# A change to a kernel

A Trainium2 kernel in raw Bass. Each change is traced through the code before it is run; then its result is given, and at the end why.

## The inputs

From the reference program:

~~~python
kernel_name = 'mk_flamingo_gated_d1_seqx_r8_256cd6'
~~~

The reference program's inputs, by name, type and shape:

~~~text
x: float32 [8, 256, 128]
ctx_512: float32 [8, 256, 64]
g_xattn: float32 [1]
g_ffn: float32 [1]
L0_xattn_Wk: float32 [128, 128]
L0_xattn_bk: float32 [128]
L0_xattn_Wq: float32 [128, 128]
L0_xattn_bq: float32 [128]
L0_xattn_Wv: float32 [128, 128]
L0_xattn_bv: float32 [128]
L0_xattn_Wck: float32 [64, 128]
L0_xattn_bck: float32 [128]
L0_xattn_Wcq: float32 [128, 128]
L0_xattn_bcq: float32 [128]
L0_xattn_Wcv: float32 [64, 128]
L0_xattn_bcv: float32 [128]
L0_xattn_Wp: float32 [128, 128]
L0_xattn_bp: float32 [128]
L0_ffn_w1: float32 [8, 512, 128]
L0_ffn_w2: float32 [8, 128, 256]
L0_ffn_router_w: float32 [8, 128]
~~~

## The kernel

This version passes the check below. Parts that the changes do not touch are left out, as marked.

~~~python
from contextlib import ExitStack
import concourse.bass as bass
from concourse import mybir
F32 = mybir.dt.float32
F32R = mybir.dt.float32r
BF16 = mybir.dt.bfloat16
ALU = mybir.AluOpType
ACT = mybir.ActivationFunctionType
AX_X = mybir.AxisListType.X
P = 128
NB, T, C = 8, 256, 128
CC = 64
H, D = 16, 8
QT = T // P
NTILE = NB * QT
STEPS = 8
GH = 4
QUAD = P // GH
SCALE = float(D) ** -0.5
MASKED = -1e30
BF16_ONES = 0x3F803F80
EPS = 1e-5
NP = 3
PART_ROWS = NP * D
ROWS = 96
MROWS = ROWS + 3
Q, K, QC, KC = range(4)
NE, INTER, TOPK = 8, 256, 2
CHUNK = 512
NTOK = NB * T
NCHUNK = NTOK // CHUNK
CT = CHUNK // P
IT = INTER // P
WCOLS = 2 * INTER + IT * C
def gated_attention_experts(nc, x, ctx_in, gates, wqk, wck, bqk, wv, wcv, wp, bvp, w12t, rwt, ones_in, scratch, out):
    with ExitStack() as es, ExitStack() as stacks:
        def kept(name, shape, dt=F32):
            return es.enter_context(nc.sbuf_tensor(name, shape, dt))
        def sb(name, shape, dt=F32):
            return es.enter_context(nc.sbuf_tensor(name, shape, dt))
        def stack_sb(name, shape, dt):
            return stacks.enter_context(nc.sbuf_tensor(name, shape, dt))
        def sem(name):
            return es.enter_context(nc.semaphore(name))
        x_all = kept("x_all", [P, NTILE, C])
        tgate = kept("tgate", [P, 2])
        ident = kept("ident", [P, P])
# ... lines 48 to 104 left out
        earlier = sb("earlier", [P, NE, NE])
# ... lines 106 to 116 left out
        y_hi = sb("y_hi", [P, 2, IT, CHUNK], F32R)
        y_lo = sb("y_lo", [P, 2, IT, CHUNK], F32R)
        out_t = sb("out_t", [P, CHUNK])
        psum = es.enter_context(nc.psum_tensor("psum", [P, 8, 512], F32))
# ... lines 121 to 126 left out
        bank_gate = [psum[:, k, :] for k in range(IT)]
        bank_up = [psum[:, IT + k, :] for k in range(IT)]
        bank_comb = [psum[:, 7, :], psum[:, 4, :]]
        bank_out = psum[:, 5, :]
        bank_turn = psum[:, 6, :]
        x_in, qk_in, w_in, rest_in = sem("x_in"), sem("qk_in"), sem("w_in"), sem("rest_in")
        ctx_loaded = [sem("ctx_loaded0"), sem("ctx_loaded1")]
# ... lines 134 to 170 left out
        comb_spread, divided = sem("comb_spread"), sem("divided")
        gate_ready, gate_read = sem("gate_ready"), sem("gate_read")
        up_ready, up_read = sem("up_ready"), sem("up_read")
        y_ready, y_rounded, y_split = sem("y_ready"), sem("y_rounded"), sem("y_split")
        gated_done = sem("gated_done")
        down_done = sem("down_done")
        out_copied, out_turned, out_added, stored = (
            sem("out_copied"), sem("out_turned"), sem("out_added"), sem("stored"))
        ROUTE = 12
        NORM = 2 * CT + 1 + CT
        def group(s):
            return s % 2, GH * (s // 2)
        LEAD, TURN = 3, 2
        FRONT_SLOTS = [(1, 0), (1, 1), (1, 3), (2, 1), (2, 3), (3, 1), (3, 3)]
        def tail_bank(b, r=3):
            return bank_turn if isinstance(b, int) and b == NB - 1 and r == 3 else bank_t
        def front_bank(b, item):
            if isinstance(b, int) and b == 0:
                return [bank_f, bank_f, bank_o, bank_t, bank_a[0], bank_a[1], bank_b[0]][item]
            return bank_f
        def pe_turn_x(pe, pc):
            pe.wait_ge(norm_step, NORM * (pc + 1))
            if not isinstance(pc, int) or pc == 1:
                pe.wait_ge(x1_step, 2 * NB)
            if not isinstance(pc, int) or pc > 0:
                pe.wait_ge(out_added, pc)
                pe.wait_ge(comb_copied, pc)
            for t in range(CT):
                mm = nc.tensor.transpose(bank_turn[:, P * t:P * (t + 1)], xn2[:, t, :], ident[:, :])
            mm.then_inc(x_turned, 1)
        def pe_route(pe, pc):
            pe.wait_ge(x_copied, pc + 1)
            for t in range(CT):
                mm = nc.tensor.matmul(bank_turn[:, NE * t:NE * (t + 1)], x_t[:, P * t:P * (t + 1)], rw_sb[:, :],
                                      start=True, stop=True)
            mm.then_inc(routed, 1)
        def pe_turn_comb(pe, pc):
            pe.wait_ge(comb_step, 2 * pc + 2)
            pe.nop(nofuse=True)
            for t in range(CT):
                mm = nc.tensor.transpose(bank_turn.bitcast(BF16)[0:3 * NE, P * t:P * (t + 1)],
                                         combparts[:, t, :, :].rearrange("p c e -> p (c e)"), identb[:, :])
            mm.then_inc(comb_turned, 1)
        def pe_turn_sum(pe, c):
            pe.wait_ge(out_copied, c + 2)
            if not isinstance(c, int) or c < NCHUNK - 1:
                pe.wait_ge(comb_copied, c + 2)
            for t in range(CT):
                mm = nc.tensor.transpose(bank_turn[:, P * t:P * (t + 1)], out_t[:, P * t:P * (t + 1)], ident[:, :])
            mm.then_inc(out_turned, 1)
        def pe_down(pe, c, e, k):
            n = (c * NE + e) * IT + k
            pe.wait_ge(y_rounded, n + 1)
            if e == 0 and k == 0:
                pe.wait_ge(out_copied, c + 1)
            col = 2 * INTER + C * k
            for i, (w, yy) in enumerate(((w_hi, y_hi), (w_lo, y_hi), (w_hi, y_lo))):
                if i == 2:
                    pe.wait_ge(y_split, n + 5)
                mm = nc.tensor.matmul(bank_out, w[:, e, col:col + C], yy[:, e % 2, k, :],
                                      start=e + k + i == 0, stop=e == NE - 1 and k == IT - 1 and i == 2)
            mm.then_inc(down_done, 1)
        DOWN_LAG = 2 * IT - 1
        def pe_chunk(pe, c, first=False, last=False):
            tok = bass.ds(c * CHUNK, CHUNK)
            pe.wait_ge(x_split, c + 1)
            def up(e, k):
                n = (c * NE + e) * IT + k
                for bank, col, read, ready in ((bank_gate[k], P * k, gate_read, gate_ready),
                                               (bank_up[k], INTER + P * k, up_read, up_ready)):
                    if first and e == 0:
                        pe.wait_ge(maxed if read is gate_read else exped, NB * STEPS * GH)
                    pe.wait_ge(read, n + 1)
                    for i, (w, xx) in enumerate(((w_hi, x_hi), (w_hi, x_lo), (w_lo, x_hi))):
                        mm = nc.tensor.matmul(bank, w[:, e, col:col + P], xx[:, tok], start=i == 0, stop=i == 2)
                    mm.then_inc(ready, 1)
            for e in range(NE):
                for k in range(IT):
                    up(e, k)
                    if k == 0:
                        if first and e == 0:
                            pe.wait_ge(consts, 6)
                            pe.wait_ge(m_copied, NB * STEPS)
                        if first and e == 1:
                            pe.wait_ge(o_copied, NB * 4)
                        if e == 0:
                            pe.wait_ge(comb_copied, c + 1)
                        if not (first and e < 2):
                            pe.wait_ge(y_ready, (c * NE + e - 1) * IT)
                        pe.nop(nofuse=True)
                        nc.tensor.matmul(bank_comb[e % 2], pick[:, e, :], comb_t[:, tok], start=True, stop=True)\
                            .then_inc(comb_spread, 1)
                    if first and (e, k) == (0, 0):
                        pe_turn_out(pe, NB - 1, 3)
                    if first and (e, k) == (0, 1):
                        pe_turn_y(pe, NB - 1)
                    if first and (e, k) == (1, 0):
                        pe_project(pe, NB - 1)
                    if first and (e, k) == (1, 1):
                        pe.wait_ge(normed, 3 * (4 * NB - 1))
                    due = IT * e + k - DOWN_LAG
                    if due >= 0:
                        pe_down(pe, c, due // IT, due % IT)
                    elif not first:
                        pe_down(pe, c - 1, NE + due // IT, due % IT)
                    if (e, k) == (1, 1) and not first:
                        pe_turn_sum(pe, c - 1)
# ... lines 278 to 284 left out
        def dve_norm_chunk(dve, pc, piece):
            if piece == 0:
                for t in range(CT):
                    nc.vector.bn_stats(stats2[:, t, :], x_all[:, CT * pc + t, :]).then_inc(norm_step, 1)
            elif piece == 1:
                dve.wait_ge(norm_step, NORM * pc + CT)
# ... lines 291 to 294 left out
                nc.vector.tensor_scalar(vareps2[:, :], meanvar2[:, :, 1], EPS, None, ALU.add)\
                    .then_inc(norm_step, 1)
            else:
                if piece == 2:
                    dve.wait_ge(rooted2, pc + 1)
                    if not isinstance(pc, int) or pc > 0:
                        dve.wait_ge(x_turned, pc)
                for t in range(2 * piece - 4, 2 * piece - 2):
                    nc.vector.tensor_scalar(xn2[:, t, :], x_all[:, CT * pc + t, :], meanvar2[:, t, 0:1],
                                            rstd2[:, t:t + 1], ALU.subtract, ALU.mult).then_inc(norm_step, 1)
        def dve_copy_x(dve, pc):
            dve.wait_ge(x_rounded, pc + 1)
            if not isinstance(pc, int) or pc > 0:
                dve.wait_ge(routed, pc)
                dve.wait_ge(x_split, pc)
            nc.vector.tensor_copy(x_t[:, :], bank_turn).then_inc(x_copied, 1)
        def dve_route(dve, pc, piece):
            step = ROUTE * pc
            r = bank_turn[:, 0:CT * NE].rearrange("p (t e) -> p t e", e=NE)
            other = prob[:, :, :].unsqueeze(2).to_broadcast([P, CT, NE, NE])
            own = prob[:, :, :].unsqueeze(3).to_broadcast([P, CT, NE, NE])
            if piece == 0:
# ... lines 317 to 319 left out
                nc.vector.scalar_tensor_tensor(out=logit[:, :, :], in0=r, scalar=1.0,
                                               in1=top[:, :].unsqueeze(2).to_broadcast([P, CT, NE]),
                                               op0=ALU.subtract, op1=ALU.subtract).then_inc(shifted_logits, 1)
            elif piece == 1:
                dve.wait_ge(expo_done, 2 * pc + 2)
                if not (isinstance(pc, int) and pc == 0):
                    nc.vector.reciprocal(silu_pos[:, :, :], silu_pos[:, :, :]).then_inc(divided, 1)
                    dve.wait_ge(divided, 2 * pc - 1)
# ... lines 328 to 337 left out
            elif piece == 2:
                dve.wait_ge(route_step, step + 4)
                if isinstance(pc, int) and pc == 0:
                    dve.wait_ge(consts, 2)
                nc.vector.tensor_tensor(above[:, :, :, :], other, own, ALU.is_gt).then_inc(route_step, 1)
# ... lines 343 to 357 left out
            elif piece == 4:
                dve.wait_ge(route_step, step + 10)
                if not isinstance(pc, int) or pc > 0:
                    dve.wait_ge(comb_turned, pc)
                nc.vector.tensor_copy(combparts[:, :, 0, :], comb[:, :, :]).then_inc(route_step, 1)
                dve.wait_ge(route_step, step + 11)
                nc.vector.tensor_tensor(combres[:, :, :], comb[:, :, :], combparts[:, :, 0, :], ALU.subtract)\
                    .then_inc(route_step, 1)
                dve.wait_ge(route_step, step + 12)
                nc.vector.tensor_copy(combparts[:, :, 1, :], combres[:, :, :]).then_inc(comb_step, 1)
                dve.wait_ge(comb_step, 2 * pc + 1)
                nc.vector.tensor_tensor(combparts[:, :, 2, :], combres[:, :, :], combparts[:, :, 1, :],
                                        ALU.subtract).then_inc(comb_step, 1)
            else:
                dve.wait_ge(comb_turned, pc + 1)
                nc.vector.tensor_copy(comb_t[:, bass.ds(pc * CHUNK, CHUNK)],
                                      bank_turn.bitcast(BF16)[0:3 * NE, 0:CHUNK]).then_inc(comb_copied, 1)
        def dve_add_sum(dve, c):
            dve.wait_ge(out_turned, c + 2)
            for t in range(CT):
                op = nc.vector.scalar_tensor_tensor(out=x_all[:, CT * c + t, :],
                                                    in0=bank_turn[:, P * t:P * (t + 1)],
                                                    scalar=tgate[:, 1:2], in1=x_all[:, CT * c + t, :],
                                                    op0=ALU.mult, op1=ALU.add)
            op.then_inc(out_added, 1)
        PREPARE = {(0, 0): (dve_norm_chunk, 0), (0, 1): (dve_norm_chunk, 1), (1, 1): (dve_norm_chunk, 2), (2, 1): (dve_norm_chunk, 3), (3, 1): (dve_copy_x,), (4, 1): (dve_route, 0), (5, 0): (dve_route, 1), (5, 1): (dve_route, 2), (6, 0): (dve_route, 3), (6, 1): (dve_route, 4), (7, 1): (dve_route, 5)}
        def dve_chunk(dve, c, first=False, last=False):
            for e in range(NE):
                for k in range(IT):
                    n = (c * NE + e) * IT + k
                    if first and (e, k) == (1, 0):
                        dve_residual(dve, NB - 1)
                    dve.wait_ge(up_ready, n + 1)
                    dve.wait_ge(gate_read, n + 3)
                    nc.vector.tensor_tensor(gated[:, k, :], silu[:, k, :], bank_up[k], ALU.mult)\
                        .then_inc(up_read, 1)
                    dve.wait_ge(up_read, n + 3)
                    dve.wait_ge(comb_spread, c * NE + e + 1)
                    dve.wait_ge(y_split, n + 1)
                    nc.vector.tensor_tensor(y[:, e % 2, k, :], gated[:, k, :], bank_comb[e % 2], ALU.mult)\
                        .then_inc(y_ready, 1)
                    if (e, k) == (2, 0) and not first:
                        dve_add_sum(dve, c - 1)
                    if not last and (e, k) in PREPARE:
                        step, *piece = PREPARE[e, k]
                        step(dve, c + 1, *piece)
        def act_round_x(act, pc):
            act.wait_ge(x_turned, pc + 1)
            nc.scalar.copy(x_hi[:, bass.ds(pc * CHUNK, CHUNK)], bank_turn).then_inc(x_rounded, 1)
        def act_exp_logits(act, pc):
            act.wait_ge(shifted_logits, pc + 1)
            if isinstance(pc, int) and pc == 0:
                nc.scalar.activation(expo[:, :, :], logit[:, :, :], ACT.Exp).then_inc(expo_done, 2)
            else:
                nc.scalar.activation(silu_neg[:, :, :], logit[:, :, :], ACT.Silu).then_inc(expo_done, 1)
                nc.scalar.activation(silu_pos[:, :, :], logit[:, :, :], ACT.Silu, scale=-1.0).then_inc(expo_done, 1)
        def act_copy_sum(act, c):
            act.wait_ge(down_done, 4 + NE * IT * (c + 1))
            act.wait_ge(out_turned, c + 1)
            nc.scalar.copy(out_t[:, :], bank_out).then_inc(out_copied, 1)
        def act_chunk(act, c, first=False, last=False):
            def round_y(e, k):
                n = (c * NE + e) * IT + k
                act.wait_ge(y_ready, n + 1)
                act.wait_ge(down_done, n + 1)
                nc.scalar.copy(y_hi[:, e % 2, k, :], y[:, e % 2, k, :]).then_inc(y_rounded, 1)
            for e in range(NE):
                for k in range(IT):
                    n = (c * NE + e) * IT + k
                    act.wait_ge(gate_ready, n + 1)
                    act.wait_ge(up_read, n + 1)
                    nc.scalar.activation(silu[:, k, :], bank_gate[k], ACT.Silu).then_inc(gate_read, 1)
                    if first and (e, k) == (0, 1):
                        act_copy_y(act, NB - 1)
                    if k == 1:
                        round_y(e, 0)
                    elif e > 0:
                        round_y(e - 1, 1)
                    if (e, k) == (1, 0) and not first:
                        act_copy_sum(act, c - 1)
                    if not last and (e, k) == (3, 1):
                        act_round_x(act, c + 1)
                    if not last and (e, k) == (5, 0):
                        act_exp_logits(act, c + 1)
            round_y(NE - 1, 1)
        def pool_root_experts(pool, pc):
            pool.wait_ge(norm_step, NORM * pc + 2 * CT + 1)
            nc.gpsimd.tensor_tensor(rstd2[:, :], vareps2[:, :], minus_half[:, :], ALU.pow).then_inc(rooted2, 1)
        def pool_split_x(pool, pc):
            pool.wait_ge(x_rounded, pc + 1)
            pool.wait_ge(x_copied, pc + 1)
            nc.gpsimd.tensor_tensor(x_lo[:, bass.ds(pc * CHUNK, CHUNK)], x_t[:, :],
                                    x_hi[:, bass.ds(pc * CHUNK, CHUNK)].bitcast(F32), ALU.subtract)\
                .then_inc(x_split, 1)
        def pool_chunk(pool, c, first=False, last=False):
            for e in range(NE):
                for k in range(IT):
                    n = (c * NE + e) * IT + k
                    pool.wait_ge(y_rounded, n + 1)
                    pool.wait_ge(down_done, n + 1)
                    nc.gpsimd.tensor_tensor(y_lo[:, e % 2, k, :], y[:, e % 2, k, :],
                                            y_hi[:, e % 2, k, :].bitcast(F32), ALU.subtract).then_inc(y_split, 1)
                    if not last and (e, k) == (0, 1):
                        pool_root_experts(pool, c + 1)
                    if not last and (e, k) == (4, 0):
                        pool_split_x(pool, c + 1)
        def chunks(eng, run):
            run(eng, 0, first=True)
            with eng.Fori(1, NCHUNK - 1) as c:
                run(eng, c)
            run(eng, NCHUNK - 1, last=True)
        def pe_scores(pe, b, par, s):
            attn, h0 = group(s)
            for j in range(GH):
                if s == attn and j == 0:
                    pe.wait_ge(stacked[QC if attn else Q], 16 * NP * (b + 1))
                    pe.wait_ge(stacked[KC if attn else K], 16 * (b + 1))
                yield
                u = (b * STEPS + s) * GH + j
                if not (isinstance(u, int) and u < 2):
                    pe.wait_ge(maxed, u - 1)
                q = qstack[par][0:ROWS, attn, h0 + j, :]
                k = kstack[par][0:ROWS, attn, h0 + j, :]
                a = bank_a[j % 2]
                if attn == 0:
                    nc.tensor.matmul(a[:, 0:P], q[:, 0:P], k[:, 0:P], start=True, stop=False)
                    nc.tensor.matmul(a[:, 0:P], identb[:, :], mask_qk[:, :], start=False, stop=True)
                    nc.tensor.matmul(a[:, P:P + T], q[:, P:T], k[:, :], start=True, stop=True)
                    mm = nc.tensor.matmul(a[:, T:T + P], identb[:, :], mask_qk[:, :], start=False, stop=True,
                                          skip_group_check=True)
                else:
                    nc.tensor.matmul(a[:, 0:T], q[:, 0:P], k[:, :], start=True, stop=True)
                    mm = nc.tensor.matmul(a[:, T:2 * T], q[:, P:T], k[:, :], start=True, stop=True)
                mm.then_inc(scored, 1)
                yield
        def pe_shifted(pe, b, par, s):
            attn, h0 = group(s)
            for j in range(GH):
                if j == 0:
                    pe.wait_ge(m_placed[s % 2], 16 * (b * 4 + s // 2 + 1))
                u = (b * STEPS + s) * GH + j
                if not (isinstance(u, int) and u < 2):
                    pe.wait_ge(exped, u - 1)
                q = qstack[par][0:MROWS, attn, h0 + j, :]
                k = kstack[par][0:MROWS, attn, h0 + j, :]
                s_b = bank_b[j % 2]
                if attn == 0:
                    nc.tensor.matmul(s_b[:, 0:T], k[:, 0:P], q[:, :], start=True, stop=True)
                    mm = nc.tensor.matmul(s_b[:, T:T + P], k[:, P:T], q[:, P:T], start=True, stop=True)
                else:
                    nc.tensor.matmul(s_b[:, 0:T], k[:, 0:P], q[:, :], start=True, stop=True)
                    mm = nc.tensor.matmul(s_b[:, T:2 * T], k[:, P:T], q[:, :], start=True, stop=True)
                mm.then_inc(shifted, 1)
                yield
        def pe_weigh(pe, b, par, s):
            attn, h0 = group(s)
            g = b * STEPS + s
            if attn == 0:
                pe.wait_ge(cleared, GH * (b * 4 + s // 2 + 1))
            else:
                pe.wait_ge(exped, GH * (g + 1))
            if s == 0:
                pe.wait_ge(front_dve, 6 * (b + 1))
            if attn == 0 and not (isinstance(g, int) and g == 0):
                pe.wait_ge(o_copied, b * 4 + s // 2)
            for key_tile in range(QT):
                for j in range(GH):
                    first = key_tile == 0
                    skip = P if attn == 0 and not first else 0
                    pr = probs[:, GH * (s % 2) + j, T * key_tile:T * (key_tile + 1) - skip]
                    mm = nc.tensor.matmul(bank_o[QUAD * j:QUAD * (j + 1), T * attn + skip:T * (attn + 1)],
                                          vext[:, par, attn, key_tile, h0 + j, :], pr, start=first,
                                          stop=True, skip_group_check=True)
                if not first:
                    mm.then_inc(weighed, 1)
                yield
        def pe_turn_max(pe, b, s):
            g = b * STEPS + s
            pe.wait_ge(msplit, 5 * (g + 1))
            if not (isinstance(g, int) and g == 0):
                pe.wait_ge(m_copied, g)
            for t in range(QT):
                mm = nc.tensor.transpose(bank_m[0:3 * GH, P * t:P * (t + 1)],
                                         mparts[:, s % 2, t, :, :].rearrange("p c h -> p (c h)"), identb[:, :])
            mm.then_inc(m_turned, 1)
        def pe_turn_out(pe, b, r):
            pair = b * 4 + r
            pe.wait_ge(o_copied, pair + 1)
            if r == 0 and not (isinstance(b, int) and b == 0):
                pe.wait_ge(x1_step, 2 * b)
            if r > 0:
                pe.wait_ge(normed, 3 * pair)
            for n in range(4):
                mm = nc.tensor.transpose(tail_bank(b, r)[:, P * n:P * (n + 1)], o_sb[:, r % 2, P * n:P * (n + 1)],
                                         ident[:, :])
            mm.then_inc(o_turned, 1)
        def pe_turn_y(pe, b):
            pe.wait_ge(normed, 3 * 4 * (b + 1))
            for t in range(QT):
                mm = nc.tensor.transpose(tail_bank(b)[:, P * t:P * (t + 1)], y_sb[:, t, :], ident[:, :])
            mm.then_inc(y_turned, 1)
        def pe_project(pe, b):
            pe.wait_ge(y_copied, b + 1)
            for t in range(QT):
                mm = nc.tensor.matmul(tail_bank(b)[:, P * t:P * (t + 1)], yT[:, P * t:P * (t + 1)], wp_sb[:, :],
                                      start=True, stop=True)
            mm.then_inc(projected, 1)
# ... lines 565 to 592 left out
        def later(b, par, s, by):
            return (b, par, s + by) if s + by < STEPS else (b + 1, 1 - par, s + by - STEPS)
        def pe_batch(pe, b, par, first=False, last=False):
            for s in range(STEPS):
# ... lines 597 to 603 left out
                for j in range(GH):
# ... lines 605 to 624 left out
                    if last and (s, j) == (4, 1):
                        pe.wait_ge(front_dve, 6 * NB)
                        pe_turn_x(pe, 0)
                    if last and (s, j) == (5, 1):
# ... lines 629 to 631 left out
        def dve_statistics(dve, b):
            for t in range(QT):
                nc.vector.bn_stats(stats[:, t, :], x_all[:, QT * b + t, :]).then_inc(ln_step, 1)
            for t in range(QT):
                dve.wait_ge(ln_step, 5 * b + 1 + t)
                dve.nop(nofuse=True)
                nc.vector.bn_aggr(meanvar[:, t, :], stats[:, t, :]).then_inc(ln_step, 1)
            dve.wait_ge(ln_step, 5 * b + 4)
            nc.vector.tensor_scalar(vareps[:, :], meanvar[:, :, 1], EPS, None, ALU.add).then_inc(ln_step, 1)
        def dve_norm_x(dve, b):
            dve.wait_ge(rooted, b + 1)
            if not (isinstance(b, int) and b == 0):
                dve.wait_ge(front_filled, 7 * (b - 1) + 1)
            for t in range(QT):
                nc.vector.tensor_scalar(xn[:, t, :], x_all[:, QT * b + t, :], meanvar[:, t, 0:1], rstd[:, t:t + 1],
                                        ALU.subtract, ALU.mult).then_inc(x_normed, 1)
        def dve_max(dve, b, s):
            attn, _ = group(s)
# ... lines 650 to 695 left out
        def dve_residual(dve, b):
            dve.wait_ge(projected, b + 1)
            nc.vector.tensor_tensor(proj_b[:, :, :], tail_bank(b)[:, 0:T].rearrange("p (t c) -> p t c", t=QT),
                                    bvp_sb[:, 2, :].unsqueeze(1).to_broadcast([P, QT, C]), ALU.add)\
                .then_inc(x1_step, 1)
            dve.wait_ge(x1_step, 2 * b + 1)
            for t in range(QT):
                op = nc.vector.scalar_tensor_tensor(out=x_all[:, QT * b + t, :], in0=proj_b[:, t, :],
                                                    scalar=tgate[:, 0:1], in1=x_all[:, QT * b + t, :],
                                                    op0=ALU.mult, op1=ALU.add)
            op.then_inc(x1_step, 1)
        PREPARE_FIRST = {(1, 1): (dve_norm_chunk, 0), (1, 3): (dve_norm_chunk, 1), (3, 1): (dve_norm_chunk, 2),
# ... lines 708 to 710 left out
        def dve_batch(dve, b, par, first=False, last=False):
            for s in range(STEPS):
# ... lines 713 to 716 left out
                for j in range(GH):
# ... lines 718 to 732 left out
                    if last and (s, j) in PREPARE_FIRST:
                        step, *piece = PREPARE_FIRST[s, j]
                        if step is dve_norm_chunk and piece == [0]:
                            dve.wait_ge(shifted, (NB - 1) * STEPS * GH)
                        step(dve, 0, *piece)
        def act_exp(act, b, s):
            attn, _ = group(s)
            width = P + T if attn == 0 else 2 * T
            g = b * STEPS + s
            for j in range(GH):
                act.wait_ge(shifted, GH * g + j + 1)
                if j == 0 and not (isinstance(g, int) and g < 2):
                    act.wait_ge(weighed, g - 1)
                nc.scalar.activation(probs[:, GH * (s % 2) + j, 0:width], bank_b[j % 2][:, 0:width], ACT.Exp,
                                     scale=SCALE).then_inc(exped, 1)
                yield
        def act_front(act, b, item):
            if item > 4:
                return
            act.wait_ge(front_filled, 7 * b + item + 1)
            if item == 0:
                nc.scalar.copy(xnT[:, :], front_bank(b, item)[:, 0:T]).then_inc(front_act, 1)
            else:
                n = item - 1
                if not isinstance(b, int) or b > 0:
                    act.wait_ge(parts_out[n], 16 * b)
                nc.scalar.activation(part[:, n, 0, :], front_bank(b, item)[:, 0:T], ACT.Identity, bias=bqk_sb[:, n:n + 1])\
                    .then_inc(front_act, 1)
        def act_front_mid(act, b, n):
            act.wait_ge(front_dve, 6 * b + n + 1)
            nc.scalar.copy(part[:, n, 1, :], resid[:, n, :]).then_inc(front_mid, 1)
        def act_copy_max(act, b, s):
            g = b * STEPS + s
            act.wait_ge(m_turned, g + 1)
            if not (isinstance(g, int) and g < 2):
                act.wait_ge(m_placed[s % 2], 16 * (b * 4 + s // 2))
            nc.scalar.copy(mrows[:, s % 2, :], bank_m[0:3 * GH, 0:T]).then_inc(m_copied, 1)
        def act_place_max(act, b, par, s):
            attn, h0 = group(s)
            act.wait_ge(m_copied, b * STEPS + s + 1)
            act.dma_start(qstack[par][ROWS:MROWS, attn, h0:h0 + GH, :], mrows[:, s % 2, :])\
                .then_inc(m_placed[s % 2], 16)
        def act_copy_out(act, b, r):
            act.wait_ge(weighed, b * STEPS + 2 * r + 2)
            if not (isinstance(b, int) and b == 0 and r < 2):
                act.wait_ge(o_turned, b * 4 + r - 1)
            nc.scalar.copy(o_sb[:, r % 2, :], bank_o).then_inc(o_copied, 1)
        def act_copy_y(act, b):
            act.wait_ge(y_turned, b + 1)
            nc.scalar.copy(yT[:, :], tail_bank(b)[:, 0:T]).then_inc(y_copied, 1)
        def act_weights_high(act, e):
            act.wait_ge(w_staged, 16 * (e + 1))
            nc.scalar.copy(w_hi[:, e, :], w_stage[:, :]).then_inc(w_hi_done, 1)
        PLACE_AT = 0
        MID_SLOTS = [(s + (j + 1) // GH, (j + 1) % GH) for s, j in FRONT_SLOTS[1:5]]
        def act_batch(act, b, par, first=False, last=False):
# ... lines 789 to 838 left out
        def pool_clear(pool, b, s, j):
            pool.wait_ge(exped, (b * STEPS + s) * GH + j + 1)
            pool.nop(nofuse=True)
            diagonal = probs[:, GH * (s % 2) + j, :].rearrange("p (a t) -> p a t", t=T)[:, :, 0:P]
            nc.gpsimd.affine_select(out=diagonal, in_=diagonal, compare_op=ALU.is_ge, fill=0.0, base=0,
                                    pattern=[[0, QT], [1, P]], channel_multiplier=-1).then_inc(cleared, 1)
        def pool_low(pool, b, n):
            pool.wait_ge(front_mid, 4 * b + n + 1)
            nc.gpsimd.tensor_tensor(part[:, n, 2, :], resid[:, n, :], part[:, n, 1, :], ALU.subtract)\
                .then_inc(low_done, 1)
        def pool_root(pool, b):
            pool.wait_ge(ln_step, 5 * b + 5)
            nc.gpsimd.tensor_tensor(rstd[:, :], vareps[:, :], minus_half[:, 0:QT], ALU.pow).then_inc(rooted, 1)
        def pool_weights_low(pool, e, half):
            pool.wait_ge(w_hi_done, e + 1)
            cols = slice(WCOLS // 2 * half, WCOLS // 2 * (half + 1))
            nc.gpsimd.tensor_tensor(w_lo[:, e, cols], w_stage[:, cols], w_hi[:, e, cols].bitcast(F32), ALU.subtract)\
                .then_inc(w_lo_done, 1)
        def pool_expert_constants(pool, n):
            if n == 0:
                pool.wait_ge(shifted, (NB - 1) * STEPS * GH)
                pool.nop(nofuse=True)
                nc.gpsimd.memset(earlier[:, :, :], 1.0).then_inc(consts, 1)
# ... lines 862 to 873 left out
        LOW_SLOTS = [(1, 0), (2, 1), (2, 3), (3, 0)]
        def pool_batch(pool, b, par, first=False, last=False):
# ... lines 876 to 894 left out
        def sp_parts_out(sp, b, n):
            sp.wait_ge(low_done, 4 * b + n + 1)
            if not (isinstance(b, int) and b == 0):
                sp.nop(nofuse=True)
                sp.wait_ge(stacked[n], 16 * (NP if n in (Q, QC) else 1) * b)
            sp.dma_start(scratch[n].rearrange("a p t -> p a t"), part[:, n, :, :]).then_inc(parts_out[n], 16)
        def sp_stack(sp, b, par, n):
            attn = n // 2
            sp.wait_ge(parts_out[n], 16 * (b + 1))
            parts = scratch[n].rearrange("a (d h) t -> a d (h t)", d=D)
            if n in (K, KC):
                sp.dma_start(kstack[par][0:NP * PART_ROWS, attn, :, :].rearrange("p h t -> p (h t)"),
                             parts.unsqueeze(0).to_broadcast([NP, NP, D, H * T])).then_inc(stacked[n], 16)
            else:
                for a in range(NP):
                    rows = slice(PART_ROWS * a, PART_ROWS * (a + 1))
                    sp.dma_start(qstack[par][rows, attn, :, :].rearrange("p h t -> p (h t)"),
                                 parts[a].unsqueeze(0).to_broadcast([NP, D, H * T])).then_inc(stacked[n], 16)
        def sp_batch(sp, b, par, first=False, last=False):
            for s in range(STEPS):
# ... lines 915 to 937 left out
                if s == 2 and not last:
                    sp_parts_out(sp, b + 1, QC)
        def words(stack, rows, par):
            return stack[par][rows].rearrange("p a h t -> p (a h t)").bitcast(mybir.dt.uint32)
        def stack_zeros(eng, stack, par):
            return eng.memset(words(stack, slice(64, ROWS), par), 0)
        def batches(eng, run):
            run(eng, 0, 0, first=True)
            with eng.Fori(0, NB // 2 - 1) as i:
                run(eng, 2 * i + 1, 1)
                run(eng, 2 * i + 2, 0)
            run(eng, NB - 1, 1, last=True)
        with nc.Block() as block:
            @block.sync
            def _(sp):
                sp.dma_start(x_all[:, 0:QT, :], x[:, 0:QT, :]).then_inc(x_in, 16)
                sp.dma_start(gate_sb[:, :], gates.unsqueeze(0).to_broadcast([P, 2])).then_inc(gate_in, 16)
                for dst, src in ((wqk_sb[:, :, :], wqk), (bqk_sb[:, :], bqk)):
                    sp.dma_start(dst, src).then_inc(qk_in, 16)
                sp.dma_start(ctxT[:, 0, :], ctx_in[0]).then_inc(ctx_loaded[0], 16)
                for dst, src in ((wck_sb[:, :], wck), (wv_sb[:, :], wv), (wcv_sb[:, :], wcv), (wp_sb[:, :], wp),
                                 (rw_sb[:, :], rwt), (bvp_sb[:, :, :], bvp.unsqueeze(0).to_broadcast([P, 3, C]))):
                    sp.dma_start(dst, src).then_inc(w_in, 16)
                sp.dma_start(x_all[:, QT:, :], x[:, QT:, :]).then_inc(rest_in, 16)
                for par in range(2):
                    sp.dma_start(words(kstack, slice(ROWS, MROWS), par), ones_in).then_inc(ones_placed, 16)
                sp.wait_ge(const_dve, 1)
                sp.wait_ge(const_pool, 8)
                for n in (Q, K):
                    sp_parts_out(sp, 0, n)
                sp_stack(sp, 0, 0, Q)
                sp_parts_out(sp, 0, QC)
                sp_stack(sp, 0, 0, K)
                sp_parts_out(sp, 0, KC)
                sp_stack(sp, 0, 0, QC)
                sp_stack(sp, 0, 0, KC)
                sp.wait_ge(const_pool, 10)
                batches(sp, sp_batch)
                with sp.Fori(0, NCHUNK) as c:
                    sp.wait_ge(out_added, c + 2)
                    sp.nop(nofuse=True)
                    sp.dma_start(out[:, bass.ds(c * CT, CT), :], x_all[:, bass.ds(c * CT, CT), :])\
                        .then_inc(stored, 16)
                sp.wait_ge(stored, 16 * NCHUNK)
            @block.gpsimd
            def _(pool):
                nc.gpsimd.memset(minus_half[:, :], -0.5).then_inc(const_pool, 1)
                nc.gpsimd.memset(ident[:, :], 0.0).then_inc(const_pool, 1)
                pool.wait_ge(const_pool, 2)
                nc.gpsimd.affine_select(out=ident[:, :], in_=ident[:, :], compare_op=ALU.not_equal, fill=1.0, base=0,
                                        pattern=[[-1, P]], channel_multiplier=1).then_inc(const_pool, 1)
                pool.wait_ge(const_pool, 3)
                for m in (identb, mask_qk):
                    nc.gpsimd.memset(m[:, :], 0.0).then_inc(const_pool, 1)
                pool.wait_ge(const_pool, 5)
                nc.gpsimd.affine_select(out=identb[:, :], in_=identb[:, :], compare_op=ALU.not_equal, fill=1.0,
                                        base=0, pattern=[[-1, P]], channel_multiplier=1).then_inc(const_pool, 1)
                nc.gpsimd.affine_select(out=mask_qk[:, :], in_=mask_qk[:, :], compare_op=ALU.is_ge, fill=MASKED,
                                        base=0, pattern=[[-1, P]], channel_multiplier=1).then_inc(const_pool, 1)
                pool_root(pool, 0)
                pool.wait_ge(rooted, 1)
                stack_zeros(nc.gpsimd, qstack, 0).then_inc(const_pool, 1)
                pool.wait_ge(const_pool, 8)
                for i in range(4):
                    pool_low(pool, 0, i)
                pool.wait_ge(low_done, 4)
                for stack in (qstack, kstack):
                    stack_zeros(nc.gpsimd, stack, 1).then_inc(const_pool, 1)
                pool.wait_ge(const_pool, 10)
                for s in range(LEAD):
                    pool_split_max(pool, 0, s)
                batches(pool, pool_batch)
                pool.nop().then_inc(y_split, 4)
                chunks(pool, pool_chunk)
            @block.scalar
            def _(act):
                act.wait_ge(gate_in, 16)
                nc.scalar.activation(tgate[:, :], gate_sb[:, :], ACT.Tanh).then_inc(gate_done, 1)
                act.wait_ge(qk_in, 32)
                for item in range(5):
                    act_front(act, 0, item)
                    if item > 1:
                        act_front_mid(act, 0, item - 2)
                act_front_mid(act, 0, KC)
                for s in range(TURN):
                    act_copy_max(act, 0, s)
                    act_place_max(act, 0, 0, s)
                batches(act, act_batch)
                act_copy_out(act, NB - 1, 3)
                act.nop().then_inc(gate_read, 2)
                act.nop().then_inc(out_copied, 1)
                chunks(act, act_chunk)
                act_copy_sum(act, NCHUNK - 1)
            @block.vector
            def _(dve):
                stack_zeros(nc.vector, kstack, 0).then_inc(const_dve, 1)
                dve.wait_ge(x_in, 16)
                dve_statistics(dve, 0)
                dve_norm_x(dve, 0)
                dve.wait_ge(qk_in, 32)
                for item in range(5):
                    dve_front(dve, 0, 0, item)
                dve.wait_ge(w_in, 16 * 6)
                for item in (5, 6):
                    dve_front(dve, 0, 0, item)
                nc.vector.memset(vext[:, :, :, :, :, D:D + 1], 1.0).then_inc(const_dve, 1)
                nc.vector.memset(vext[:, :, :, :, :, D + 1:], 0.0).then_inc(const_dve, 1)
                nc.vector.memset(vext[:, 1, :, :, :, 0:D], 0.0).then_inc(const_dve, 1)
                dve.wait_ge(rest_in, 16)
                dve.wait_ge(gate_done, 1)
                for s in range(LEAD):
                    for _step in dve_max(dve, 0, s):
                        pass
                batches(dve, dve_batch)
                dve.nop().then_inc(up_read, 2)
                dve.nop().then_inc(out_added, 1)
                dve_norm_out(dve, NB - 1, 3)
                chunks(dve, dve_chunk)
                dve_add_sum(dve, NCHUNK - 1)
            @block.tensor
            def _(pe):
                pe.wait_ge(const_pool, 3)
                pe_front(pe, 0, 0, 0)
                pe.wait_ge(qk_in, 32)
                for item in range(1, 4):
                    pe_front(pe, 0, 0, item)
                pe.wait_ge(w_in, 16 * 6)
                for item in range(4, 7):
                    pe_front(pe, 0, 0, item)
                pe.wait_ge(front_dve, 6)
                pe.wait_ge(const_pool, 7)
                for s in range(LEAD):
                    for n, _step in enumerate(pe_scores(pe, 0, 0, s)):
                        if n == GH and s > 0:
                            pe_turn_max(pe, 0, s - 1)
                pe.wait_ge(const_dve, 4)
                pe.wait_ge(ones_placed, 32)
                batches(pe, pe_batch)
                for _half in pe_weigh(pe, NB - 1, 1, STEPS - 1):
                    pass
                pe.nop().then_inc(down_done, 4)
                pe.nop().then_inc(out_turned, 1)
                chunks(pe, pe_chunk)
                for n in range(NE * IT - DOWN_LAG, NE * IT):
                    pe_down(pe, NCHUNK - 1, n // IT, n % IT)
                pe_turn_sum(pe, NCHUNK - 1)
def kernel(**inputs):
    import numpy as np
    from concourse import bacc
    from concourse.bass_utils import run_bass_kernel_spmd
    def a(name):
        return np.asarray(inputs[name])
    def turned(w):
        return np.ascontiguousarray(w.reshape(*w.shape[:-1], H, D).swapaxes(-1, -2).reshape(w.shape))
    x = "L0_xattn_"
    arrays = {
        "x": np.ascontiguousarray(a("x").reshape(NTILE, P, C).transpose(1, 0, 2)),
        "ctx_in": np.ascontiguousarray(a("ctx_512").transpose(0, 2, 1)),
# ... lines 1096 to 1101 left out
        "w12t": np.concatenate([
            a("L0_ffn_w1").transpose(2, 0, 1),
            a("L0_ffn_w2").reshape(NE, C, IT, P).transpose(3, 0, 2, 1).reshape(P, NE, IT * C)], 2),
        "ones_in": np.full((NP, H * T), BF16_ONES, np.uint32),
        "rwt": np.ascontiguousarray(a("L0_ffn_router_w").T),
    }
    nc = bacc.Bacc("TRN2", target_bir_lowering=False, num_devices=1)
    args = {n: nc.dram_tensor(n, v.shape, mybir.dt.from_np(v.dtype), kind="ExternalInput").ap()
            for n, v in arrays.items()}
    args["scratch"] = [nc.dram_tensor(f"parts{n}", (NP, P, T), BF16, kind="Internal").ap() for n in range(4)]
    args["out"] = nc.dram_tensor("out", (P, NTILE, C), F32, kind="ExternalOutput").ap()
    gated_attention_experts(nc, **args)
    r = run_bass_kernel_spmd(nc, [arrays], core_ids=[0])
    return r.results[0]["out"].transpose(1, 0, 2).reshape(NB, T, C)
~~~

## The check

Each version is built for the chip and then run in the instruction-level simulator with its race detector on. The run must end, and the outputs must be finite and agree with the reference within bounds. A version can fail by a data race, a semaphore race, a deadlock, NaN or inf, wrong values, a read of memory that it has not written, or a refusal by the build. The simulator fills memory that was never written with NaN and refuses most reads of bytes that still belong to an earlier tile.

## Change 1, to the kernel above

~~~diff
--- before.py
+++ after.py
@@ -211,13 +211,19 @@
                 mm = nc.tensor.transpose(bank_turn.bitcast(BF16)[0:3 * NE, P * t:P * (t + 1)],
                                          combparts[:, t, :, :].rearrange("p c e -> p (c e)"), identb[:, :])
             mm.then_inc(comb_turned, 1)
+        def sum_pieces(c):
+            last = isinstance(c, int) and c == NCHUNK - 1
+            return (range(0, CT // 2), range(CT // 2, CT)) if last else (range(CT),)
+        sum_banks = [bank_turn, bank_gate[0]]
         def pe_turn_sum(pe, c):
-            pe.wait_ge(out_copied, c + 2)
             if not isinstance(c, int) or c < NCHUNK - 1:
                 pe.wait_ge(comb_copied, c + 2)
-            for t in range(CT):
-                mm = nc.tensor.transpose(bank_turn[:, P * t:P * (t + 1)], out_t[:, P * t:P * (t + 1)], ident[:, :])
-            mm.then_inc(out_turned, 1)
+            for i, tiles in enumerate(sum_pieces(c)):
+                pe.wait_ge(out_copied, c + 2 + i)
+                for t in tiles:
+                    mm = nc.tensor.transpose(sum_banks[i][:, P * t:P * (t + 1)], out_t[:, P * t:P * (t + 1)],
+                                             ident[:, :])
+                mm.then_inc(out_turned, 1)
         def pe_down(pe, c, e, k):
             n = (c * NE + e) * IT + k
             pe.wait_ge(y_rounded, n + 1)
@@ -244,6 +250,9 @@
                     for i, (w, xx) in enumerate(((w_hi, x_hi), (w_hi, x_lo), (w_lo, x_hi))):
                         mm = nc.tensor.matmul(bank, w[:, e, col:col + P], xx[:, tok], start=i == 0, stop=i == 2)
                     mm.then_inc(ready, 1)
+                    if first and (e, k) == (0, 0) and read is gate_read:
+                        for _half in pe_weigh(pe, NB - 1, 1, STEPS - 1):
+                            pass
             for e in range(NE):
                 for k in range(IT):
                     up(e, k)
@@ -373,13 +382,14 @@
                 nc.vector.tensor_copy(comb_t[:, bass.ds(pc * CHUNK, CHUNK)],
                                       bank_turn.bitcast(BF16)[0:3 * NE, 0:CHUNK]).then_inc(comb_copied, 1)
         def dve_add_sum(dve, c):
-            dve.wait_ge(out_turned, c + 2)
-            for t in range(CT):
+            for i, t in [(i, t) for i, tiles in enumerate(sum_pieces(c)) for t in tiles]:
+                dve.wait_ge(out_turned, c + 2 + i)
                 op = nc.vector.scalar_tensor_tensor(out=x_all[:, CT * c + t, :],
-                                                    in0=bank_turn[:, P * t:P * (t + 1)],
+                                                    in0=sum_banks[i][:, P * t:P * (t + 1)],
                                                     scalar=tgate[:, 1:2], in1=x_all[:, CT * c + t, :],
                                                     op0=ALU.mult, op1=ALU.add)
-            op.then_inc(out_added, 1)
+                if t == sum_pieces(c)[i][-1]:
+                    op.then_inc(out_added, 1)
         PREPARE = {(0, 0): (dve_norm_chunk, 0), (0, 1): (dve_norm_chunk, 1), (1, 1): (dve_norm_chunk, 2), (2, 1): (dve_norm_chunk, 3), (3, 1): (dve_copy_x,), (4, 1): (dve_route, 0), (5, 0): (dve_route, 1), (5, 1): (dve_route, 2), (6, 0): (dve_route, 3), (6, 1): (dve_route, 4), (7, 1): (dve_route, 5)}
         def dve_chunk(dve, c, first=False, last=False):
             for e in range(NE):
@@ -396,6 +406,11 @@
                     dve.wait_ge(y_split, n + 1)
                     nc.vector.tensor_tensor(y[:, e % 2, k, :], gated[:, k, :], bank_comb[e % 2], ALU.mult)\
                         .then_inc(y_ready, 1)
+                    if last and (e, k) == (NE - 1, IT - 1):
+                        dve.wait_ge(y_rounded, n + 1)
+                        dve.wait_ge(y_split, n + 4)
+                        nc.vector.tensor_tensor(y_lo[:, e % 2, k, :], y[:, e % 2, k, :],
+                                                y_hi[:, e % 2, k, :].bitcast(F32), ALU.subtract).then_inc(y_split, 1)
                     if (e, k) == (2, 0) and not first:
                         dve_add_sum(dve, c - 1)
                     if not last and (e, k) in PREPARE:
@@ -414,7 +429,9 @@
         def act_copy_sum(act, c):
             act.wait_ge(down_done, 4 + NE * IT * (c + 1))
             act.wait_ge(out_turned, c + 1)
-            nc.scalar.copy(out_t[:, :], bank_out).then_inc(out_copied, 1)
+            for tiles in sum_pieces(c):
+                cols = slice(P * tiles[0], P * (tiles[-1] + 1))
+                nc.scalar.copy(out_t[:, cols], bank_out[:, cols]).then_inc(out_copied, 1)
         def act_chunk(act, c, first=False, last=False):
             def round_y(e, k):
                 n = (c * NE + e) * IT + k
@@ -453,6 +470,8 @@
             for e in range(NE):
                 for k in range(IT):
                     n = (c * NE + e) * IT + k
+                    if last and (e, k) == (NE - 1, IT - 1):
+                        continue
                     pool.wait_ge(y_rounded, n + 1)
                     pool.wait_ge(down_done, n + 1)
                     nc.gpsimd.tensor_tensor(y_lo[:, e % 2, k, :], y[:, e % 2, k, :],
@@ -973,12 +992,16 @@
                 sp_stack(sp, 0, 0, KC)
                 sp.wait_ge(const_pool, 10)
                 batches(sp, sp_batch)
-                with sp.Fori(0, NCHUNK) as c:
+                with sp.Fori(0, NCHUNK - 1) as c:
                     sp.wait_ge(out_added, c + 2)
                     sp.nop(nofuse=True)
                     sp.dma_start(out[:, bass.ds(c * CT, CT), :], x_all[:, bass.ds(c * CT, CT), :])\
                         .then_inc(stored, 16)
-                sp.wait_ge(stored, 16 * NCHUNK)
+                for i, tiles in enumerate(sum_pieces(NCHUNK - 1)):
+                    sp.wait_ge(out_added, NCHUNK + 1 + i)
+                    rows = slice(CT * (NCHUNK - 1) + tiles[0], CT * (NCHUNK - 1) + tiles[-1] + 1)
+                    sp.dma_start(out[:, rows, :], x_all[:, rows, :]).then_inc(stored, 16)
+                sp.wait_ge(stored, 16 * (NCHUNK + 1))
             @block.gpsimd
             def _(pool):
                 nc.gpsimd.memset(minus_half[:, :], -0.5).then_inc(const_pool, 1)
@@ -1023,9 +1046,9 @@
                     act_copy_max(act, 0, s)
                     act_place_max(act, 0, 0, s)
                 batches(act, act_batch)
-                act_copy_out(act, NB - 1, 3)
                 act.nop().then_inc(gate_read, 2)
                 act.nop().then_inc(out_copied, 1)
+                act_copy_out(act, NB - 1, 3)
                 chunks(act, act_chunk)
                 act_copy_sum(act, NCHUNK - 1)
             @block.vector
@@ -1073,8 +1096,6 @@
                 pe.wait_ge(const_dve, 4)
                 pe.wait_ge(ones_placed, 32)
                 batches(pe, pe_batch)
-                for _half in pe_weigh(pe, NB - 1, 1, STEPS - 1):
-                    pass
                 pe.nop().then_inc(down_done, 4)
                 pe.nop().then_inc(out_turned, 1)
                 chunks(pe, pe_chunk)
~~~

### Trace

1. Hunks in order.
- `sum_pieces`, `sum_banks`, `pe_turn_sum`: the last sum is cut into tiles 0-1 (`bank_turn`, bank 6) and tiles 2-3 (`bank_gate[0]`, bank 0). Touches `out_copied`, `out_turned`.
- `pe_chunk`: the last `pe_weigh` moves in, between the gate and up matmuls of (0,0).
- `dve_add_sum`: two pieces, `out_added` once per piece.
- `dve_chunk`: the last `y_lo` is written by the Vector engine, incrementing `y_split`.
- `act_copy_sum`: `out_t` from `bank_out` in two pieces.
- `pool_chunk`: the last `y_lo` is skipped.
- SP: loop of three stores, then two static stores; final `stored` wait changed.
- ACT: `act_copy_out(7,3)` goes after the two nops. PE: the old `pe_weigh` call is removed.

2. `out_copied` counts, with NTOK = 2048 and NCHUNK = 4. The nop gives 1; sums 0, 1, 2 give 2, 3, 4; sum 3 gives 5 and 6. `pe_turn_sum(3)` waits for `c + 2 + i` = 5, 6. In the Fori `c` is no int, so there is one piece with i = 0; the last chunk calls with c-1 = 2, also one piece, columns 0:512. `pe_down` waits for at most 4. These agree.

3. `out_turned`: nop 1, then 2, 3, 4, then 5 and 6. `dve_add_sum(3)` waits 5 for t = 0, 1 and 6 for t = 2, 3. `act_copy_sum(3)` waits for 4, reached by sum 2. `out_added`: 1, then 2, 3, 4, then 5 after t = 1 and 6 after t = 3. SP waits 2, 3, 4 in the loop, then `NCHUNK + 1 + i` = 5, 6. Rows are 12:14 and 14:16, which cover the remaining four. `stored` gets 3 + 2 increments of 16 = 80 = 16 * 5, and only that full count is waited for.

4. Can the halves collide? ACT writes `out_t` columns 256:512 while PE reads 0:256: disjoint. ACT reads bank 5 while PE writes bank 6; then PE writes bank 0 while the Vector engine reads bank 6. Different banks each time, which is what the Trainium skill's PSUM page asks for. The first store reads rows 12-13 while the adds write 14-15: disjoint.

5. Is bank 0 free at the second piece? Its last reader is the Silu of (7,0), n = 62. `gate_read` from it is awaited before `gated`, then `y_ready`, `y_rounded`, `pe_down`, `down_done`; `act_copy_sum(3)` waits for 4 + 64 = 68, and PE waits for `out_copied` 6 behind that. Closed by the chain. The columns P*2:P*4 are written by the transposes before the adds read those same columns, so no unwritten PSUM is read.

6. Is bank 6 free at the first piece? `dve_add_sum(2)` read it in chunk 3 at (2,0), before later `y_ready` increments on that in-order queue; all of those precede `down_done` 68. The `comb_copied` wait for the last chunk was conditional before as well, and the e = 0 matmul waits for `comb_copied` 4. No open reader remains.

7. `y_split`. Pool's nop gives 4, its operations n = 0..62 bring 67. The last n is (3*8+7)*2+1 = 63. The Vector engine waits for `y_split` n+4 = 67, so its own increment makes 68, and `pe_down` for n = 63 waits for n+5 = 68. Could the two incrementing engines mix? No: 67 requires every Pool increment. PE's wait for 67 at n = 62 cannot be met by the new increment in place of a Pool one.

8. The removed Pool waits were `y_rounded` 64 and `down_done` 64. The new subtract keeps `y_rounded`; does it lose the protection of `y_lo[1,1]` last used by n = 59? `round_y(7,1)` waits for `down_done` 64, meaning 60 downs finished including n = 59, before `y_rounded` reaches 64. The order is carried over. `y` itself was written by the same engine just before, and `y_rounded` 64 follows `y_ready` 64, so the read after write has a semaphore, one of the cures that the skill's VectorE page names. Operands are all SBUF from partition 0, so both inputs start in the same quadrant; the output is the F32R tensor as on Pool, the inputs fp32 views.

9. Does that wait close a cycle? `y_rounded` 64 needs down n = 59, issued by PE at (7,0) as due = 11. That down needs `y_rounded` 60 and `y_split` 64, both earlier. Up n = 63 feeds the product already finished. No cycle.

10. The moved `pe_weigh(7, 1, 7)`: attn = 1, h0 = 12, g = 63; it waits for `exped` 256 and increments `weighed` to 64. Before it PE now waits for `x_split` 1, `maxed` 256 and `gate_read` 1. `gate_read` 1 comes from ACT's nop, which now precedes `act_copy_out`, whose wait is `weighed` 64. With the old ACT order this would have been a cycle; the reordering opens it. Whether a nop increment could be merged past the following wait: the same form stands on the Vector queue, where `up_read` nop precedes `dve_norm_out(7,3)`, which needs work PE issues after the `up_read` wait; nothing printed shows such merging.

11. Can `x_split` 1 depend on `weighed` 64? Pool, ACT and the Vector engine call nothing for chunk 0 of x between `batches` and `chunks`, and the chunk bodies handle only `c + 1`. Those steps therefore lie in the batch bodies (left out), which ended before the old weigh's consumer `act_copy_out(7,3)`. `maxed` and `exped` 256 also come from those batches. No printed wait ties them to 64.

12. Banks around the moved weigh: the gate matmuls write bank 0, guarded by `maxed`. The weigh writes `bank_o`; its definition is left out. The comb matmul on bank 4 at e = 1 waits for `o_copied` 32, consistent with bank 4 being it, and gate and up wait on other semaphores. The new first use touches bank 0 alone before the weigh. `pe_turn_out(7,3)` still waits for `o_copied` 32, after up(0,0). `start` clears bits in its own bank only, and the gate group has stopped.

13. Do chunk buffers that may reuse attention storage get written before the late weigh has read `probs` and `vext`? `gate_ready` 1 now fires before the weigh. But ACT passes `act_copy_out` with `weighed` 64 before its first Silu; `gated`, `y`, `y_hi` and `y_lo` follow that Silu by semaphores. The early `down_done` 4 and `out_copied` 1 free nothing sooner: `round_y` is on ACT behind the same wait, and the first `pe_down` has the `normed` 93 wait in front and needs `y_rounded` 1.

14. Forecast: every changed count agrees and no cycle or overlap is found. The riskiest new access is the weigh behind `gate_ready`, closed by ACT's `act.wait_ge(weighed, ...)` ahead of `chunks` and by the nops moved before it. The left-out batch bodies remain the small uncertainty. The version should pass.

Verdict before the run: it passes the check (chance of passing: 90 in 100).

### Result

The version passed the check.

## Why change 1 passed

A near version failed with a data race:

~~~text
PsumBankConflict: PSUM bank conflict (core 0): DVE READ(psum) and the earlier PE WRITE(psum) both use PSUM bank 6, partitions 0-31, and nothing orders them: the earlier instruction is PE instruction #2832 and engine DVE is only synchronized with PE instructions through #2830.
Prior Instruction I-7647 :  PE Matmult out=[dt.float32@psum_set+3456:[[4096, 128], [1, 128]]] in=[dt.float32@ident_set:[[128, 128], [1, 128]], dt.float32@out_t_set+384:[[512, 128], [1, 128]]] start_tensor_calc=True stop_tensor_calc=True is_transpose=True tile_size=(128, 128) tile_position=(0, 0)  update:S[out_turned]++1
[cut]
~~~

From that version to this one:

~~~diff
--- before.py
+++ after.py
@@ -215,4 +215,5 @@
             last = isinstance(c, int) and c == NCHUNK - 1
             return (range(0, CT // 2), range(CT // 2, CT)) if last else (range(CT),)
+        sum_banks = [bank_turn, bank_gate[0]]
         def pe_turn_sum(pe, c):
             if not isinstance(c, int) or c < NCHUNK - 1:
@@ -221,5 +222,5 @@
                 pe.wait_ge(out_copied, c + 2 + i)
                 for t in tiles:
-                    mm = nc.tensor.transpose(bank_turn[:, P * t:P * (t + 1)], out_t[:, P * t:P * (t + 1)],
+                    mm = nc.tensor.transpose(sum_banks[i][:, P * t:P * (t + 1)], out_t[:, P * t:P * (t + 1)],
                                              ident[:, :])
                 mm.then_inc(out_turned, 1)
@@ -385,5 +386,5 @@
                 dve.wait_ge(out_turned, c + 2 + i)
                 op = nc.vector.scalar_tensor_tensor(out=x_all[:, CT * c + t, :],
-                                                    in0=bank_turn[:, P * t:P * (t + 1)],
+                                                    in0=sum_banks[i][:, P * t:P * (t + 1)],
                                                     scalar=tgate[:, 1:2], in1=x_all[:, CT * c + t, :],
                                                     op0=ALU.mult, op1=ALU.add)
~~~

The change lets the Vector engine add tiles 0-1 of the last sum while PE is still transposing tiles 2-3. `dve_add_sum` waits for `out_turned` 5, which PE gives after its first two transposes, and nothing orders those reads against the next two. `sum_banks = [bank_turn, bank_gate[0]]` keeps this right: the second piece is written to bank 0 while bank 6 is being read.

The near version wrote both pieces into `bank_turn`. Its message names a DVE read against a PE transpose at psum+3456 = 6 * 512 + 384, that is bank 6, tile 3, taking `out_t`+384. DVE was synchronized only through #2830, likely the transpose of tile 1, which carries the increment to 5; #2832 is that of tile 3. The columns differ, but the rule in the message and in the Trainium skill's PSUM page goes by bank and 32-partition quadrant.

Bank 0 is free by then. Its last Silu, n = 62, lies before the `down_done` 68 that `act_copy_sum` waits for, and PE waits for `out_copied` 6 after that. The moved `pe_weigh` ends because `act.nop().then_inc(gate_read, 2)` now precedes `act_copy_out`, which waits for `weighed` 64.

The trace in hindsight. The forecast was right. Step 4 decided it: "PE writes bank 0 while the Vector engine reads bank 6" is the pair that the near version put into one bank, and step 5 shows that bank 0 is free. The counts hold: `out_copied` 6, `y_split` 4 + 63 + 1 = 68, `stored` 16 * 5 = 80, `down_done` 4 + 60 = 64 for the reuse of `y_lo`. Step 11 rested on left-out batch bodies, step 12 on the unprinted `bank_o`, and step 10 argued about nop merging by likeness to the Vector queue. The pass settles these three doubts for the simulator; a run on the chip is not run. Step 14 ranked the weigh above the split banks as the riskiest access.

To carry over. When one wait on a PSUM result is split so that a reader starts after the first piece, check that the later pieces are written to another bank or quadrant, or are ordered against that read, since disjoint columns of one bank and 32-partition quadrant still conflict when nothing orders the two. Then check that the borrowed bank's last reader is ordered before the new write.
